# A change to a kernel

A Trainium2 kernel in raw Bass. Each change is traced through the code before it is run; then its result is given, and at the end why.

## The inputs

From the reference program:

~~~python
kernel_name = 'mk_metaformer_d1_conv_nchw512_r4_9ae4a3'
~~~

The reference program's inputs, by name, type and shape:

~~~text
x: float32 [16, 128, 48, 48]
L0_conv_norm_w: float32 [128]
L0_conv_norm_b: float32 [128]
L0_conv_fc1_w: float32 [128, 8]
L0_conv_fc1_b: float32 [8]
L0_conv_fc2_w: float32 [8, 128]
L0_conv_fc2_b: float32 [128]
L0_conv_Win: float32 [4, 32, 64]
L0_conv_conv_w: float32 [4, 32, 1, 3, 3]
L0_conv_conv_b: float32 [4, 32]
L0_conv_Wx: float32 [4, 10, 32]
L0_conv_Wdt: float32 [4, 32, 8]
L0_conv_dt_bias: float32 [4, 32]
L0_conv_A_log: float32 [4, 32, 1]
L0_conv_Dp: float32 [4, 32]
L0_conv_onorm_w: float32 [4, 32]
L0_conv_onorm_b: float32 [4, 32]
L0_conv_Wout: float32 [4, 32, 32]
L0_conv_proj_w: float32 [128, 128]
L0_conv_proj_b: float32 [128]
L0_conv_skip_scale: float32 [1]
L0_ffn_gate_weight: float32 [128, 16]
L0_ffn_w1: float32 [16, 128, 128]
L0_ffn_b1: float32 [16, 128]
L0_ffn_w2: float32 [16, 128, 128]
L0_ffn_b2: float32 [16, 128]
~~~

## The kernel

This version passes the check below. Parts that the changes do not touch are left out, as marked.

~~~python
from contextlib import ExitStack
import concourse.bass as bass
from concourse import mybir
ALU = mybir.AluOpType
ACT = mybir.ActivationFunctionType
AX_X = mybir.AxisListType.X
F32 = mybir.dt.float32
U32 = mybir.dt.uint32
I32 = mybir.dt.int32
F16 = mybir.dt.float16
BF16 = mybir.dt.bfloat16
B, C, HH, WW = 16, 128, 48, 48
L = HH * WW
KD = 4
DC = C // KD
E, DFF = 16, 128
CAP = L // E * 2
R1 = C // 16
TH = 3
TL = L // TH
CH = TL // 2
CR = CH // WW
TR = HH // TH
# ... lines 24 to 28 left out
TT = NT // TH
RW = C + E
SR, SG = 6, 3
SP_ = SR * E
BITS = 30
QD, RD = 16, 18
EG = 8
CHUNK = CAP // 3
# ... lines 37 to 49 stand in the diff
    return slice(t * TL, (t + 1) * TL)
def halves(ap):
    return ap.rearrange("p (a n) -> p a n", a=2)
def done(b, t=TH - 1):
    return b * TH + (t + 1)
def both(b, t=TH - 1):
# ... lines 56 to 60 left out
def build_program(nc, x, mats, vecs, fc1, gate, winx, convw, w1, b1, w2, b2, out):
# ... lines 62 to 64 left out
    with ExitStack() as keep:
        psum = keep.enter_context(nc.psum_tensor("psum", [128, 8, 512], F32))
        whole(nc, keep, psum, x, mats, vecs, fc1, gate, winx, convw, w1, b1, w2, b2, rows_dram, acc_dram, slots_dram, out)
class Program:
    at6 = at7 = n6 = n7 = 0
    def begin(self, s):
# ... lines 71 to 79 stand in the diff
    def bank7(self):
        self.n7 += 1
        return self.at7 + self.n7
    def nothing(self, *args):
        pass
    load = conv = u = z = zs = exp_tables = pre = clamp = soft = delta = du = decay = spread_b = spread_c = nothing
    dbu = scan = hc = dpu = fc1 = relu1 = fc2 = sex = se = nothing
    yc = sq2 = var2 = rstd2 = yn = g = cen1 = sq1 = var1 = rstd1 = xn = xs = stack = nothing
# ... lines 88 to 94 stand in the diff
    fetch = flip = flipped = put = nothing
IDLE = Program()
def first_norm(eng, b, par):
    eng.cen1(b, par, 0)
    eng.cen1(b, par, 1)
    eng.sq1(b, 0)
# ... lines 101 to 112 left out
    for t in range(TH):
        eng.xs(b, par, t)
    for t in range(TH):
        eng.stack(b, par, t)
def step(eng, s, par, mix=True, last=False, search=True, stream=True, older=True, first=False, fin=True):
    eng.begin(s)
    m = eng if mix else IDLE
    q = eng if search else IDLE
    f = eng if mix and not last else IDLE
    nxt, other = s + 1, 1 - par
    entered = [0] * E
    counted, summed = [], []
# ... lines 125 to 144 stand in the diff
                eng.gather(s, par, j + 2)
            entered[j] = eng.bank6()
            eng.turn(s, j, entered[j])
            eng.turned(s, j, entered[j])
    def leave(j, tables=True):
        if stream:
            settle()
            k = eng.bank7()
            eng.layer1(s, j, k, entered[j])
            eng.before(s, j, k)
            if j % 4 == 3:
                eng.gelu(s, j // 4, k)
                if tables and (mix or search):
                    eng.exp_tables()
        if (stream and j >= 4) or (older and j < 4):
            k = eng.bank6()
            eng.layer2(s, j, k)
            eng.weigh(s, j, k)
            eng.scatter(s, par, j, k)
    def unit(n):
        if fin:
            k = eng.bank6()
            eng.flip(s, n, k)
            eng.flipped(s, n, k)
            if n + 2 < FU:
                eng.fetch(s, n + 2)
            eng.put(s, n, k)
    def conv(first_part, end):
        for p in range(first_part, end):
            m.conv(s, p // 6, p % 6)
# ... lines 175 to 182 left out
    conv(0, 6)
    m.u(s, 0)
    k = q.bank7()
    q.affinity_turn(s, k)
    q.affinity_copy(s, k)
    q.affinity_rows(s)
# ... lines 189 to 379 stand in the diff
    m.sq3(s, 1, last)
# ... lines 381 to 437 stand in the diff
    enter(15)
    leave(15)
def image_steps(eng):
    begin_with = eng.begin
    begin_with(0)
    first_norm(eng, 0, 0)
# ... lines 444 to 451 left out
    step(eng, 15, 1, last=True)
# ... lines 453 to 455 left out
def whole(nc, ctx, psum, x, mats, vecs, fc1, gate, winx, convw, w1, b1, w2, b2, rows_dram, acc_dram, slots_dram, out):
    def sb(name, shape, dt=F32):
        return ctx.enter_context(nc.sbuf_tensor(name, shape, dt))
    m_all = sb("m_all", [128, len(MATS), 128])
    M = {n: m_all[:, i, :] for i, n in enumerate(MATS)}
# ... lines 461 to 470 left out
    X = [sb(f"X{i}", [128, L]) for i in range(2)]
    XS = [sb(f"XS{i}", [128, PL]) for i in range(2)]
    zsum = [sb(f"zsum{i}", [128, TH]) for i in range(2)]
# ... lines 474 to 481 left out
    DU = sb("DU", [128, L])
    stacks.append([buf[0:96, at:at + SL] for buf in (DH, DU) for at in (0, SL)])
    se1 = sb("se1", [R1, 1])
    sex = sb("sex", [128, 1])
    s1 = sb("s1", [128, 3])
    winxs = DU[0:96, 0:KD * DC].rearrange("p (k d) -> p k d", k=KD)
    convws = DU[0:96, 128:128 + KD * 3 * DC].rearrange("p (k j d) -> p k j d", k=KD, j=3)
    projw = DU[:, 512:640]
    b2s = DU[0:80, 640:768]
    b2t = DU[0:80, 768:896]
    ints = DU[:, 1024:1024 + SP_].bitcast(I32).rearrange("p (i e) -> p i e", e=E)
# ... lines 493 to 498 stand in the diff
    LG = sb("LG", [128, SG, SR, E])
    lgst = sb("lgst", [128, 2, SG, SR])
# ... lines 501 to 508 stand in the diff
    GT1, EQ1, P1, P2 = (hots[0:SP_, i * SG * 128:(i + 1) * SG * 128] for i in range(4))
    si, qd, rd = (sb(n, [128, SG, SR, E], I32) for n in ("si", "qd", "rd"))
    iota_q, iota_r = sb("iota_q", [128, QD], I32), sb("iota_r", [128, RD], I32)
    nval = sb("nval", [128, NT])
    OQ, ON = (hots[:, i * 768:i * 768 + 768].bitcast(F16).rearrange("p (i e q) -> p i e q", i=SR, e=E) for i in range(2))
    OR = hots[:, 1536:2400].bitcast(F16).rearrange("p (i e q) -> p i e q", i=SR, e=E)
    IX = sb("IX", [128, 2 * EG * RD])
    LR = sb("LR", [128, CHUNK])
    base = sb("base", [CHUNK, 1])
    IDX, IDA = ([sb(f"{n}{i}", [CHUNK, 48], U32) for i in range(2)] for n in ("IDX", "IDA"))
# ... lines 519 to 521 left out
    b2p = sb("b2p", [80, C], BF16)
    pick = sb("pick", [80, E], BF16)
    G = [sb(f"G{i}", [CHUNK, 3, RW]) for i in range(NG)]
    GT = sb("GT", [CHUNK, NH, 3])
    XG = [sb(f"XG{i}", [128, CAP]) for i in range(2)]
    PH = sb("PH", [128, NH, CAP])
# ... lines 528 to 534 stand in the diff
             "tokens_pe xt stats moments r4_ln rstd4 shifted lg_exp normed lg_sum lg_rec aff aff_rows "
             "searched hot hot_scaled indexed kept gelu "
             "bank6_pe bank6_clear bank7_pe bank7_clear "
             "pool_turn sp_turn acc_stored rows_stored slots_stored slots_loaded acc_added").split()
    S = {n: ctx.enter_context(nc.semaphore("m_" + n)) for n in names}
    x_loaded, gathered, fetched, put_done, stacked = (
        [ctx.enter_context(nc.semaphore(f"m_{n}{i}")) for i in range(c)]
        for n, c in (("x_loaded", 2), ("gathered", NG), ("fetched", 2), ("put", 2), ("stacked", TH)))
    block = ctx.enter_context(nc.Block())
    bank6, bank7 = psum[:, 6, :], psum[:, 7, :]
# ... lines 545 to 550 left out
    def _(sp):
        for dst, src in ((m_all[:], mats), (v_all[:], vecs), (fc1s[:], fc1), (gates[:], gate),
                         (winxs, winx), (convws[:, 0:2], convw[:, 0:2]), (b1s[:], b1)):
            sp.dma_start(dst, src).then_inc(S["consts"], 16)
        for j in range(3):
            for dx in range(3):
                sp.dma_start(convws[DC * j:DC * j + DC, 2:KD, dx, :],
                             convw[DC * dx:DC * dx + DC, 2:KD, j, :]).then_inc(S["consts"], 16)
        sp.dma_start(X[0][:], x[0]).then_inc(x_loaded[0], 16)
        sp.wait_ge(S["border_zero"], 5)
        for row in (0, 32, 64):
            sp.dma_start(b2s[row:row + E, :], b2).then_inc(S["consts"], 16)
        sp.dma_start(w1s[:], w1).then_inc(S["weights"], 16)
        sp.dma_start(w2s[:], w2).then_inc(S["weights"], 16)
        class Sync(Program):
# ... lines 566 to 586 left out
            def store_slots(self, s, k):
                sp.wait_ge(S["bank7_clear"], k)
                sp.dma_start(slots_dram[s - 1, 0:128 * 2 * EG * RD].rearrange("(p c) -> p c", p=128),
                             IX[:]).then_inc(S["slots_stored"], 16)
                wait(sp, S["slots_stored"], s * 16)
                own = slots_dram[s - 1].rearrange("(e o) -> e o", e=EG)[:, 0:QD * 2 * EG * RD].rearrange("e (q c) -> e q c", q=QD)
                for grp in range(2):
                    for c in range(3):
                        row, col = grp * 24 + c * EG, grp * EG * RD + c * (RD // 3)
                        sp.dma_start(LR[row:row + EG, :].rearrange("e (q r) -> e q r", q=QD),
                                     own[:, :, col:col + RD // 3]).then_inc(S["slots_loaded"], 16)
            def fetch(self, s, n):
                if n == 0:
                    wait(sp, S["acc_added"], (s - 2) * (48 * E))
                elif n >= 2:
                    wait(sp, S["bank6_pe"], self.at6 + self.n6)
# ... lines 603 to 610 left out
    def _(pool):
        for i in range(2):
            nc.gpsimd.memset(XS[i][:], 0.0).then_inc(S["border_zero"], 1)
        nc.gpsimd.memset(DU[0:80, 640:896], 0.0).then_inc(S["border_zero"], 1)
        nc.gpsimd.memset(base[:], float(L // 2)).then_inc(S["border_zero"], 1)
        nc.gpsimd.memset(LR[:], 0.0).then_inc(S["border_zero"], 1)
        nc.gpsimd.iota(iota_q[:], [[1, QD]], base=0, channel_multiplier=0).then_inc(S["ints"], 1)
        nc.gpsimd.iota(iota_r[:], [[QD, RD]], base=0, channel_multiplier=0).then_inc(S["ints"], 1)
# ... lines 619 to 625 stand in the diff
            def gather(self, s, par, j):
                img, of = (s - 2, par) if j < E else (s - 1, 1 - par)
                e = j % E
                wait(pool, S["indexed"], img + 1)
                wait(pool, S["rows_stored"], (img + 1) * 16)
                wait(pool, S["kept"], img * E + (e + 1 - NG))
# ... lines 632 to 637 left out
            def scatter(self, s, par, j, k):
# ... lines 639 to 644 left out
                for c in range(3):
                    col = e // EG * 24 + c * EG + e % EG
                    nc.gpsimd.indirect_dma_start(acc_dram, bass.IndirectOffsetOnAxis(IDA[of][:, col:col + 1], 0),
                                                 Y[e % NY][:, c, :], None, compute_op=ALU.add).then_inc(S["acc_added"], 16)
# ... lines 649 to 651 left out
    def _(act):
# ... lines 653 to 657 left out
        class Scalar(Program):
# ... lines 659 to 671 left out
            def zs(self, s, t):
                act.wait_ge(S["z_pe"], done(s, t))
                nc.scalar.activation(halves(ZS[:, third(t)]), slot(psum, t), ACT.Silu).then_inc(S["zs"], 1)
# ... lines 675 to 686 left out
            def sex(self, s, k):
                act.wait_ge(S["bank7_pe"], k)
                nc.scalar.activation(sex[:], bank7[:, 0:1], ACT.Exp, bias=fc2_neg, scale=-1.0).then_inc(S["bank7_clear"], 1)
            def sq2(self, s, t):
                act.wait_ge(S["yc_pe"], done(s, t))
                self.square(NORM2[t], t, "sq2")
            def rstd2(self, s, t):
                act.wait_ge(S["var2_pe"], done(s, t))
                self.rstd("ln2", 2, s, t, "rstd2", "eps_ln")
# ... lines 696 to 703 left out
            def xs(self, b, par, t):
                act.wait_ge(S["xn"], both(b))
                view = interior(par, t)
                nc.scalar.activation(view, view, ACT.Identity, bias=V["norm_b"],
                                     accum_out=zsum[par][:, t:t + 1]).then_inc(S["xs"], 1)
# ... lines 709 to 731 left out
            def affinity_copy(self, s, k):
                act.wait_ge(S["bank7_pe"], k)
                nc.scalar.activation(A[:], bank7[0:SP_, 0:SG * 128], ACT.Copy).then_inc(S["bank7_clear"], 1)
            def affinity_rows(self, s):
                wait(act, S["aff"], s)
                nc.scalar.activation(XT[:, :, C:RW].rearrange("p (i g) e -> p g i e", g=SG), LG[:], ACT.Copy).then_inc(S["aff_rows"], 1)
            def hot_scale(self, s, g):
                wait(act, S["hot"], (s - 1) * 6 + 2 * g + 2)
                for i in range(SR):
                    n = i * SG + g
                    last = nc.scalar.activation(ON[:, i], OQ[:, i], ACT.Copy, scale=nval[:, n:n + 1])
                last.then_inc(S["hot_scaled"], 1)
            def turned(self, s, j, k):
                act.wait_ge(S["bank6_pe"], k)
                nc.scalar.activation(XG[j % 2][:], bank6[:, 0:CAP], ACT.Copy).then_inc(S["bank6_clear"], 1)
                nc.scalar.activation(GT[:, j % NH, :], G[j % NG][:, :, C + j], ACT.Copy).then_inc(S["kept"], 1)
            def before(self, s, j, k):
                act.wait_ge(S["bank7_pe"], k)
                nc.scalar.activation(PH[:, j % NH, :], bank7[:, 0:CAP], ACT.Identity,
                                     bias=b1s[:, j:j + 1]).then_inc(S["bank7_clear"], 1)
            def gelu(self, s, n, k):
                act.wait_ge(S["bank7_clear"], k)
# ... lines 754 to 756 left out
                act.wait_ge(S["bank6_pe"], k)
                wait(act, put_done[n % 2], (s - 3) * 48 + n // 2 * 16)
                nc.scalar.activation(OT[n % 2][:], bank6[:, 0:3 * 128], ACT.Copy).then_inc(S["bank6_clear"], 1)
        image_steps(Scalar())
    @block.vector
# ... lines 762 to 768 stand in the diff
        v.tensor_scalar(fc2_neg, V["fc2_b"], -1.0, None, ALU.mult).then_inc(S["prep_vec"], 1)
        dve.wait_ge(S["prep_exp"], 1)
        v.tensor_scalar(a_neg, a_exp, -1.0, None, ALU.mult).then_inc(S["prep_vec"], 1)
        dve.wait_ge(S["prep_mm"], 4)
        v.tensor_copy(wdelta[:], psum[:, 0, 0:128]).then_inc(S["prep_done"], 1)
        v.tensor_copy(projc[:], psum[:, 2, 0:128]).then_inc(S["prep_done"], 1)
        v.tensor_tensor(proj_c, psum[:, 4, 0:1], V["proj_b"], ALU.add).then_inc(S["prep_done"], 1)
        v.tensor_copy(gatec[:], psum[:, 6, 0:E]).then_inc(S["prep_done"], 1)
        nd = S["tables_done"]
        v.tensor_copy(nval[:], token).then_inc(nd, 1)
        v.tensor_scalar(less, ints[0:SP_].rearrange("p i e -> p (i e)"), 0, None, ALU.is_lt).then_inc(nd, 1)
        dve.wait_ge(nd, 2)
        v.tensor_scalar(ints, ints, E - 1, None, ALU.bitwise_and).then_inc(nd, 1)
        dve.wait_ge(nd, 3)
        v.tensor_scalar(sums[:], ints[0:SP_].rearrange("p i e -> p (i e)"), 0, None, ALU.is_equal).then_inc(nd, 1)
        dve.wait_ge(nd, 4)
        v.tensor_tensor(before_it[:], sums[:], less, ALU.mult).then_inc(nd, 1)
# ... lines 786 to 791 stand in the diff
        dve.wait_ge(S["b2_parts"], 2)
        v.tensor_copy(b2p[32:64, :], b2t[32:64, :]).then_inc(S["b2_parts"], 1)
        v.tensor_copy(b2p[64:80, :], b2t[64:80, :]).then_inc(S["b2_parts"], 1)
        dve.wait_ge(S["b2_parts"], 4)
        v.tensor_tensor(b2s[64:80, :], b2t[64:80, :], b2p[64:80, :], ALU.subtract).then_inc(S["b2_parts"], 1)
        dve.wait_ge(S["b2_parts"], 5)
        v.tensor_copy(b2p[64:80, :], b2s[64:80, :]).then_inc(S["b2_parts"], 1)
        dve.wait_ge(nd, 7)
        dve.wait_ge(S["b2_parts"], 6)
        dve.wait_ge(S["prep_vec"], 6)
        dve.wait_ge(S["prep_done"], 4)
        dve.wait_ge(S["border_zero"], 5)
# ... lines 804 to 809 left out
        class Vector(Program):
            engine = dve
            def clamp(self, s, t):
                dve.wait_ge(S["pre_pe"], done(s, t))
                v.tensor_scalar(halves(CL[:, third(t)]), slot(psum, t), V["dt_bias"], SOFTPLUS_MAX,
                                ALU.add, ALU.min).then_inc(S["clamped"], 1)
# ... lines 816 to 822 left out
            def dbu(self, s, t):
                dve.wait_ge(S["bc_pe"], done(s, t))
                dve.wait_ge(S["du"], done(s, t))
                v.tensor_tensor(halves(DU[:, third(t)]), halves(DU[:, third(t)]), slot(psum, t),
                                ALU.mult).then_inc(S["dbu"], 1)
            def scan(self, s, t):
                dve.wait_ge(S["decay"], done(s, t))
                dve.wait_ge(S["dbu"], done(s, t))
                if t:
                    wait(dve, S["h"], done(s, t - 1))
                v.tensor_tensor_scan(DH[:, third(t)], CL[:, third(t)], DU[:, third(t)],
                                     DH[:, t * TL - 1:t * TL] if t else 0.0, ALU.mult, ALU.add).then_inc(S["h"], 1)
            def hc(self, s, t):
                dve.wait_ge(S["cc_pe"], done(s, t))
                dve.wait_ge(S["h"], done(s, t))
                v.tensor_tensor(halves(DU[:, third(t)]), halves(DH[:, third(t)]), slot(psum, t),
                                ALU.mult).then_inc(S["hc"], 1)
            def dpu(self, s, t):
                dve.wait_ge(S["hc"], done(s, t))
                v.scalar_tensor_tensor(DU[:, third(t)], U[:, third(t)], V["Dp"], DU[:, third(t)],
                                       ALU.mult, ALU.add).then_inc(S["dpu"], 1)
# ... lines 844 to 865 left out
            def xm_turned(self, s, par, t):
                dve.wait_ge(S["out_pe"], done(s, t))
                wait(dve, S["se_done"], s + 1)
                back = U[64:128].rearrange("p (h w) -> p w h", w=WW)[:, 16 * t:16 * t + 16, :]
                v.scalar_tensor_tensor(back.rearrange("p (a w) h -> p a w h", a=2),
                                       interior(par, t)[64:128].rearrange("p (a h) w -> p a h w", a=2),
                                       s1[64:128, 2:3], ps_rows(TAIL[t])[64:128], ALU.mult, ALU.mult).then_inc(S["xm_turned"], 1)
# ... lines 873 to 884 left out
            def stats(self, s, t):
                dve.wait_ge(S["xt"], done(s, t))
                for i in range(TT * t, TT * t + TT):
                    last = v.bn_stats(ST[:, i, :], XT[:, i, 0:C])
                last.then_inc(S["stats"], 1)
# ... lines 890 to 900 left out
            def lg_scale(self, s):
                wait(dve, S["rstd4"], s)
                v.tensor_tensor(LG[:], XT[:, :, C:RW].rearrange("p (i g) e -> p g i e", g=SG),
                                mom[:, 4].rearrange("p (i g) -> p g i", g=SG).unsqueeze(3).to_broadcast([128, SG, SR, E]),
                                ALU.mult).then_inc(S["shifted"], 1)
            def lg_shift(self, s):
                v.scalar_tensor_tensor(mom[:, 5], mom[:, 0], -0.5, mom[:, 4], ALU.mult, ALU.mult).then_inc(S["shifted"], 1)
# ... lines 908 to 910 left out
                v.tensor_tensor(LG[:], LG[:], lgst[:, 0].unsqueeze(3).to_broadcast([128, SG, SR, E]),
                                ALU.subtract).then_inc(S["shifted"], 1)
            def normalise(self, s, t):
                if t == 0:
                    wait(dve, S["acc_stored"], s * 16)
                for i in range(TT * t, TT * t + TT):
                    last = v.tensor_scalar(XT[:, i, 0:C], XT[:, i, 0:C], mom[:, 4, i:i + 1], mom[:, 5, i:i + 1],
                                           ALU.mult, ALU.add)
                last.then_inc(S["normed"], 1)
            def lg_norm(self, s):
                wait(dve, S["lg_exp"], s)
                v.tensor_reduce(lgst[:, 1], LG[:], AX_X, ALU.add).then_inc(S["lg_sum"], 1)
                wait(dve, S["lg_sum"], s)
                v.reciprocal(lgst[:, 1], lgst[:, 1]).then_inc(S["lg_rec"], 1)
                wait(dve, S["lg_rec"], s)
                v.tensor_tensor(LG[:], LG[:], lgst[:, 1].unsqueeze(3).to_broadcast([128, SG, SR, E]),
                                ALU.mult).then_inc(S["aff"], 1)
# ... lines 928 to 956 stand in the diff
                v.tensor_copy(ob[:, 0:4], bank7[0:SP_, 0:4]).then_inc(S["bank7_clear"], 1)
# ... lines 958 to 976 stand in the diff
                dve.wait_ge(S["bank7_clear"], k)
                v.tensor_scalar(qd[:], si[:], QD - 1, None, ALU.bitwise_and).then_inc(S["searched"], 1)
# ... lines 979 to 985 stand in the diff
                                iota_q[:].unsqueeze(1).unsqueeze(1).to_broadcast([128, SR, E, QD]),
                                ALU.is_equal).then_inc(S["hot"], 1)
                v.tensor_tensor(OR, rd[:, g].unsqueeze(3).to_broadcast([128, SR, E, RD]),
                                iota_r[:].unsqueeze(1).unsqueeze(1).to_broadcast([128, SR, E, RD]),
                                ALU.is_equal).then_inc(S["hot"], 1)
            def slots_sum(self, s, g, k):
                dve.wait_ge(S["bank7_pe"], k)
                if g == 0:
                    wait(dve, S["slots_stored"], (s - 1) * 16)
                    v.tensor_copy(IX[:], bank7[:, 0:2 * EG * RD]).then_inc(S["bank7_clear"], 1)
                else:
                    v.tensor_tensor(IX[:], bank7[:, 0:2 * EG * RD], IX[:], ALU.add).then_inc(S["bank7_clear"], 1)
            def columns(self, s, par, k):
                dve.wait_ge(S["bank7_pe"], k)
                wait(dve, S["acc_added"], (s - 2) * (48 * E))
                v.tensor_scalar(IDX[1 - par][:], bank7[0:CHUNK, 0:48], float(L // 2), None, ALU.add)
                v.tensor_scalar(IDA[1 - par][:], bank7[0:CHUNK, 0:48], base[:], None, ALU.add).then_inc(S["bank7_clear"], 1)
                dve.wait_ge(S["bank7_clear"], k)
                v.tensor_scalar(base[:], base[:], float(L), None, ALU.add).then_inc(S["indexed"], 1)
            def weigh(self, s, j, k):
# ... lines 1006 to 1009 left out
                v.tensor_tensor(Y[e % NY][:], bank6[0:CHUNK, 0:3 * C].rearrange("p (c n) -> p c n", c=3),
                                GT[:, e % NH, :].unsqueeze(2).to_broadcast([CHUNK, 3, C]),
                                ALU.mult).then_inc(S["bank6_clear"], 1)
        image_steps(Vector())
    @block.tensor
    def _(pe):
        mm = nc.tensor.matmul
        def full(ps, weights, src, at=0):
            for a in range(2):
                last = mm(psum[:, 2 * ps + a, 0:CH], weights, src[:, at + a * CH:at + (a + 1) * CH], start=True, stop=True)
# ... lines 1020 to 1031 left out
        class Tensor(Program):
            engine = pe
            def conv(self, s, t, part):
                a, dx = divmod(part, 3)
                if part == 0:
                    wait(pe, stacked[t], (s + 1) * (3 * KD * 16))
                    if t < 2:
                        wait(pe, S["xt"], s * TH + (t + 2 - TH))
                for k in range(KD):
                    img = stacks[t][k].rearrange("p (h w) -> p h w", w=PW)[:, :, dx:dx + WW]
                    last = mm(psum[32 * k:32 * k + 32, 2 * t + a, 0:CH], wconv[:, k, dx, :],
                              in_order(k, img, a), start=(dx == 0), stop=(dx == 2))
                if part == 5:
                    last.then_inc(S["conv_pe"], 1)
            def z(self, s, par, t, a):
                if a == 0:
                    pe.wait_ge(S["u"], done(s, t))
                for k in range(KD):
                    img = XS[par][:].rearrange("p (h w) -> p h w", w=PW)[:, 1:1 + HH, 1:1 + WW]
                    last = mm(psum[32 * k:32 * k + 32, 2 * t + a, 0:CH], M["WZ"][:, 32 * k:32 * k + 32],
                              in_order(k, img, 2 * t + a), start=True, stop=True)
                if a == 1:
                    last.then_inc(S["z_pe"], 1)
# ... lines 1055 to 1057 left out
            def fc1(self, s, par, k):
                wait(pe, S["bank7_clear"], k - 1)
                for n in range(TH):
                    last = mm(bank7[0:R1, 0:1], fc1s[:], zsum[par][:, n:n + 1], start=(n == 0), stop=(n == TH - 1))
                last.then_inc(S["bank7_pe"], 1)
            def fc2(self, s, k):
                wait(pe, S["bank7_clear"], k - 1)
                mm(bank7[:, 0:1], M["FC2"][0:R1], se1[:], start=True, stop=True).then_inc(S["bank7_pe"], 1)
# ... lines 1066 to 1068 left out
            def spread_c(self, s, t):
                pe.wait_ge(S["dbu"], done(s, t))
                full(t, M["WCC"], U, t * TL).then_inc(S["cc_pe"], 1)
            def yc(self, s, t):
                pe.wait_ge(S["dpu"], done(s, t))
                if t == 2:
                    pe.wait_ge(S["yn"], done(s, 0))
                full(NORM2[t], M["CEN32"], DU, t * TL).then_inc(S["yc_pe"], 1)
            def var2(self, s, t):
                pe.wait_ge(S["sq2"], done(s, t))
                if t == 0:
                    pe.wait_ge(S["hc"], done(s))
                else:
                    wait(pe, S["ln2"], done(s, t - 1))
                full(2, M["J32"], SQ[t % 2]).then_inc(S["var2_pe"], 1)
# ... lines 1084 to 1099 left out
            def mix_out(self, s, t, last_image):
# ... lines 1101 to 1108 left out
                for a in range(2):
                    for k in range(KD):
                        last = mm(psum[32 * k:32 * k + 32, 2 * TAIL[t] + a, 0:CH], M["WOUT"][:, 32 * k:32 * k + 32],
                                  in_order(k, seq, 2 * t + a), start=True, stop=True)
                last.then_inc(S["out_pe"], 1)
            def cen3(self, s, t):
                pe.wait_ge(S["xm_turned"], done(s))
# ... lines 1116 to 1123 left out
            def tokens(self, s, par, t):
                pe.wait_ge(S["x2"], done(s, t))
                for i in range(TT):
# ... lines 1127 to 1129 left out
                    last = mm(tile[:, C:RW], X[par][:, at:at + 128], gatec[:], start=True, stop=True)
                last.then_inc(S["tokens_pe"], 1)
            def affinity_turn(self, s, k):
                wait(pe, S["bank7_clear"], k - 1)
                wait(pe, S["aff"], s)
                for g in range(SG):
                    last = nc.tensor.transpose(bank7[0:SP_, g * 128:g * 128 + 128], LG[:, g].rearrange("p i e -> p (i e)"), M["IDENT"])
# ... lines 1137 to 1152 stand in the diff
                last.then_inc(S["bank7_pe"], 1)
            def slots_pe(self, s, g, k):
                wait(pe, S["bank7_clear"], k - 1)
                wait(pe, S["hot_scaled"], (s - 1) * 3 + (g + 1))
                for grp in range(2):
                    es = slice(grp * EG, grp * EG + EG)
                    for i in range(SR):
                        last = mm(bank7[:, grp * EG * RD:(grp + 1) * EG * RD], ON[:, i, es].rearrange("p e q -> p (e q)"),
                                  OR[:, i, es].rearrange("p e r -> p (e r)"), start=(i == 0), stop=(i == SR - 1))
                last.then_inc(S["bank7_pe"], 1)
            def slots_turn(self, s, k):
                wait(pe, S["bank7_clear"], k - 1)
                wait(pe, S["slots_loaded"], s * 96)
                nc.tensor.transpose(bank7[0:CHUNK, 0:128], LR[:], M["IDENT"]).then_inc(S["bank7_pe"], 1)
            def turn(self, s, j, k):
                wait(pe, S["bank6_clear"], k - 1)
                wait(pe, gathered[j % NG], (s - 2) * (E // NG * 48) + (j // NG + 1) * 48)
                for c in range(3):
                    last = nc.tensor.transpose(bank6[:, c * CHUNK:(c + 1) * CHUNK], G[j % NG][:, c, 0:C],
                                               M["IDENT"][0:CHUNK, 0:CHUNK])
                last.then_inc(S["bank6_pe"], 1)
            def layer1(self, s, j, k, turned):
                wait(pe, S["bank7_clear"], k - 1)
                pe.wait_ge(S["bank6_clear"], turned)
                mm(bank7[:, 0:CAP], w1s[:, j, :], XG[j % 2][:], start=True, stop=True).then_inc(S["bank7_pe"], 1)
            def layer2(self, s, j, k):
# ... lines 1179 to 1183 left out
                for c in range(3):
                    last = mm(bank6[0:CHUNK, c * C:(c + 1) * C], PH[:, e % NH, c * CHUNK:(c + 1) * CHUNK], w2s[:, e, :],
                              start=False, stop=(c == 2))
                last.then_inc(S["bank6_pe"], 1)
            def flip(self, s, n, k):
                wait(pe, S["bank6_clear"], k - 1)
                wait(pe, fetched[n % 2], (s - 3) * 48 + (n // 2 + 1) * 16)
                for c in range(3):
                    last = nc.tensor.transpose(bank6[:, c * 128:c * 128 + 128], FT[n % 2][:, c, :], M["IDENT"])
                last.then_inc(S["bank6_pe"], 1)
        image_steps(Tensor())
def kernel(**inputs):
# ... lines 1196 to 1250 left out
    args = [nc.dram_tensor("in_" + n, a.shape, mybir.dt.from_np(a.dtype), kind="ExternalInput").ap()
# ... lines 1252 to 1256 left out
~~~

## The check

Each version is built for the chip and then run in the instruction-level simulator with its race detector on. The run must end, and the outputs must be finite and agree with the reference within bounds. A version can fail by a data race, a semaphore race, a deadlock, NaN or inf, wrong values, a read of memory that it has not written, or a refusal by the build. The simulator fills memory that was never written with NaN and refuses most reads of bytes that still belong to an earlier tile.

## Change 1, to the kernel above

~~~diff
--- before.py
+++ after.py
@@ -37,13 +37,19 @@
 DIAG = QD * EG * RD * 2 + RD
 NG, NH, NY = 4, 8, 4
 FU = 6
-SEARCH_OPS = 2 * BITS + 11
+ROUNDS = BITS // 2
+SEARCH_OPS = 3 * ROUNDS + 11
 MATS = ["J128", "CEN128", "CEN32", "J32", "IDENT", "WZ", "WXT", "WDTT", "WB", "WCC", "WOUT", "PROJ", "FC2"]
 VECS = ["norm_w", "norm_b", "conv_b", "dt_bias", "A_log", "Dp", "onorm_w", "onorm_b", "proj_b", "fc1_b", "fc2_b",
         "skip", "eps_in", "eps_ln"]
 def wait(eng, semaphore, value):
     if not isinstance(value, int) or value > 0:
         eng.wait_ge(semaphore, value)
+def digit_shift(r):
+    return BITS - 2 - 2 * r - 20
+def shifted_eight(r):
+    by, word = digit_shift(r), 130 << 23
+    return (word << by) % 2 ** 32 if by >= 0 else word >> -by
 def slot(psum, s):
     return psum[:, 2 * s:2 * s + 2, 0:CH]
 def third(t):
@@ -71,9 +77,9 @@
         self.n6 = self.n7 = 0
         if isinstance(s, int):
             self.at6 = 0 if s < 3 else 560 if s == 17 else 598 if s == 18 else 38 * s - 86
-            self.at7 = (0, 2, 41)[s] if s < 3 else 864 if s == 17 else 880 if s == 18 else 55 * s - 69
+            self.at7 = (0, 2, 26)[s] if s < 3 else 624 if s == 17 else 640 if s == 18 else 40 * s - 54
         else:
-            self.at6, self.at7 = s * 38 - 86, s * 55 - 69
+            self.at6, self.at7 = s * 38 - 86, s * 40 - 54
     def bank6(self):
         self.n6 += 1
         return self.at6 + self.n6
@@ -88,7 +94,7 @@
     mix_out = xm_turned = xm = cen3 = sq3 = var3 = rstd3 = proj = pr = x2 = nothing
     tokens = xt = stats = store_acc = moments = rstd4 = nothing
     lg_scale = lg_shift = lg_exp = normalise = lg_norm = store_rows = nothing
-    affinity_turn = affinity_copy = affinity_rows = begin_search = count = total = decide = nothing
+    affinity_turn = affinity_copy = affinity_rows = begin_search = count = ahead = total = decide = nothing
     above = cross = bases = ranks = places = places_turn = digits = nothing
     hot = hot_scale = slots_pe = slots_sum = store_slots = slots_turn = columns = nothing
     gather = turn = turned = layer1 = before = gelu = layer2 = weigh = scatter = nothing
@@ -125,20 +131,16 @@
     def settle():
         if summed:
             q.decide(s, *summed.pop())
-    def sra():
-        srb()
+    def ra():
         settle()
-        n = counted[-1] + 1 if counted else 0
-        if n < BITS:
+        n = len(counted)
+        if n < ROUNDS:
+            counted.append(n)
             q.count(s, n)
-            counted.append(n)
-            counted.append(n)
-    def srb():
-        if len(counted) > 1:
-            n = counted.pop()
-            counted[:] = [n]
-            summed.append((n, q.bank7()))
-            q.total(s, *summed[0])
+            q.ahead(s, n)
+    def rb():
+        summed.append((counted[-1], q.bank7()))
+        q.total(s, *summed[0])
     def enter(j):
         if stream:
             if j + 2 < E or search:
@@ -189,191 +191,189 @@
     q.begin_search(s, k)
     enter(0)
     q.normalise(s, 0)
-    sra()
+    ra()
     conv(6, 8)
-    srb()
+    rb()
     leave(0)
     q.normalise(s, 1)
-    sra()
+    ra()
     conv(8, 10)
-    srb()
-    enter(1)
+    rb()
     q.normalise(s, 2)
     q.store_rows(s, par)
-    sra()
+    enter(1)
+    ra()
     conv(10, 12)
     m.u(s, 1)
-    srb()
-    sra()
+    rb()
     leave(1)
+    ra()
     conv(12, 14)
-    srb()
-    sra()
+    rb()
+    ra()
+    conv(14, 16)
+    rb()
     enter(2)
-    conv(14, 16)
-    srb()
-    sra()
-    leave(2)
+    ra()
     conv(16, 18)
     m.u(s, 2)
-    srb()
-    sra()
+    rb()
+    leave(2)
+    ra()
+    m.z(s, par, 0, 0)
+    m.z(s, par, 0, 1)
+    m.zs(s, 0)
+    rb()
     enter(3)
-    for t in range(TH):
-        m.z(s, par, t, 0)
-        srb()
-        sra()
-        m.z(s, par, t, 1)
-        m.zs(s, t)
-    srb()
+    ra()
+    m.z(s, par, 1, 0)
+    m.z(s, par, 1, 1)
+    m.zs(s, 1)
+    rb()
+    ra()
+    m.z(s, par, 2, 0)
+    m.z(s, par, 2, 1)
+    m.zs(s, 2)
+    rb()
     leave(3, False)
     m.exp_tables()
     for t in range(TH):
-        sra()
+        ra()
         m.pre(s, t)
         m.clamp(s, t)
         m.soft(s, t)
-        srb()
+        rb()
     settle()
     k = m.bank7()
     m.fc1(s, par, k)
     m.relu1(s, k)
-    sra()
     enter(4)
-    srb()
+    ra()
     m.delta(s, 0)
     m.du(s, 0)
     m.decay(s, 0)
+    rb()
     m.spread_b(s, 0)
-    sra()
+    settle()
+    k = m.bank7()
+    m.fc2(s, k)
+    m.sex(s, k)
     m.delta(s, 1)
     m.du(s, 1)
     m.decay(s, 1)
     m.dbu(s, 0)
-    srb()
     leave(4)
+    ra()
     m.spread_c(s, 0)
     m.spread_b(s, 1)
-    k = m.bank7()
-    m.fc2(s, k)
-    m.sex(s, k)
+    rb()
     m.scan(s, 0)
-    sra()
     m.delta(s, 2)
     m.du(s, 2)
     m.decay(s, 2)
-    srb()
     m.dbu(s, 1)
     enter(5)
+    ra()
     m.spread_c(s, 1)
     m.spread_b(s, 2)
+    rb()
     m.hc(s, 0)
     m.dpu(s, 0)
-    sra()
     m.yc(s, 0)
     m.sq2(s, 0)
     m.scan(s, 1)
-    srb()
     leave(5)
+    settle()
+    q.above(s)
+    m.dbu(s, 2)
+    kc = q.bank7()
+    q.cross(s, kc)
+    m.spread_c(s, 2)
+    m.hc(s, 1)
+    m.dpu(s, 1)
+    q.bases(s, kc)
+    m.yc(s, 1)
+    m.sq2(s, 1)
+    m.scan(s, 2)
+    enter(6)
+    q.ranks(s)
+    m.hc(s, 2)
+    m.var2(s, 0)
+    m.rstd2(s, 0)
+    m.dpu(s, 2)
+    leave(6)
     if fin:
         eng.fetch(s, 0)
         eng.fetch(s, 1)
-    m.dbu(s, 2)
-    sra()
-    m.spread_c(s, 2)
-    m.hc(s, 1)
-    m.dpu(s, 1)
-    m.yc(s, 1)
-    m.sq2(s, 1)
-    srb()
-    enter(6)
-    m.scan(s, 2)
-    sra()
-    m.hc(s, 2)
-    m.var2(s, 0)
-    srb()
-    m.rstd2(s, 0)
-    m.dpu(s, 2)
-    leave(6)
-    sra()
     m.se(s, k)
+    q.places(s)
+    kp = q.bank7()
+    q.places_turn(s, kp)
     m.yn(s, 0)
     m.yc(s, 2)
-    srb()
+    q.digits(s, kp)
     m.g(s, 0)
     m.var2(s, 1)
-    sra()
     m.sq2(s, 2)
     m.rstd2(s, 1)
-    unit(0)
-    srb()
-    sra()
     enter(7)
+    q.hot(s, 0)
+    q.hot_scale(s, 0)
     m.yn(s, 1)
     f.cen1(nxt, other, 0)
-    srb()
     m.g(s, 1)
     m.var2(s, 2)
-    sra()
     f.sq1(nxt, 0)
     m.rstd2(s, 2)
     leave(7)
-    srb()
-    sra()
-    unit(1)
-    srb()
+    kg = [q.bank7()]
+    q.slots_pe(s, 0, kg[0])
+    q.slots_sum(s, 0, kg[0])
     m.yn(s, 2)
     f.cen1(nxt, other, 1)
-    sra()
     m.g(s, 2)
     f.var1(nxt, 0)
-    srb()
+    q.hot(s, 1)
     f.sq1(nxt, 1)
     f.rstd1(nxt, 0)
-    while counted[-1:] != [BITS - 1] or len(counted) > 1:
-        sra()
-        srb()
+    q.hot_scale(s, 1)
     enter(8)
-    settle()
-    q.above(s)
     f.xn(nxt, other, 0)
-    k = q.bank7()
-    q.cross(s, k)
     f.cen1(nxt, other, 2)
     f.var1(nxt, 1)
-    q.bases(s, k)
-    q.ranks(s)
     f.sq1(nxt, 2)
     f.rstd1(nxt, 1)
     leave(8)
-    q.places(s)
+    kg.append(q.bank7())
+    q.slots_pe(s, 1, kg[1])
+    q.slots_sum(s, 1, kg[1])
+    unit(0)
     f.xn(nxt, other, 1)
     m.mix_out(s, 0, last)
     f.var1(nxt, 2)
-    k = q.bank7()
-    q.places_turn(s, k)
     f.rstd1(nxt, 2)
     enter(9)
-    q.digits(s, k)
+    m.xm_turned(s, par, 0)
     f.xn(nxt, other, 2)
     m.mix_out(s, 1, last)
     m.mix_out(s, 2, last)
-    leave(9)
-    unit(2)
-    m.xm_turned(s, par, 0)
-    q.hot(s, 0)
-    q.hot_scale(s, 0)
+    q.hot(s, 2)
+    q.hot_scale(s, 2)
     for t in range(TH):
         f.xs(nxt, other, t)
+    leave(9)
+    unit(1)
+    m.xm_turned(s, par, 1)
+    m.xm_turned(s, par, 2)
+    kg.append(q.bank7())
+    q.slots_pe(s, 2, kg[2])
+    q.slots_sum(s, 2, kg[2])
+    q.store_slots(s, kg[2])
     for t in range(TH):
         f.stack(nxt, other, t)
-    m.xm_turned(s, par, 1)
-    m.xm_turned(s, par, 2)
     enter(10)
     m.xm(s, par, 0)
     m.cen3(s, 0)
-    kg = [q.bank7()]
-    q.slots_pe(s, 0, kg[0])
     m.sq3(s, 0, last)
     m.xm(s, par, 1)
     m.cen3(s, 1)
@@ -381,57 +381,46 @@
     m.xm(s, par, 2)
     m.cen3(s, 2)
     m.var3(s, 0)
-    q.slots_sum(s, 0, kg[0])
-    q.hot(s, 1)
+    leave(10)
     m.rstd3(s, 0)
-    q.hot_scale(s, 1)
     m.sq3(s, 2, last)
-    leave(10)
     m.var3(s, 1)
     m.proj(s, 0)
+    unit(2)
     m.rstd3(s, 1)
     enter(11)
     m.var3(s, 2)
-    kg.append(q.bank7())
-    q.slots_pe(s, 1, kg[1])
     m.pr(s, 0)
     m.x2(s, par, 0)
     m.proj(s, 1)
     m.rstd3(s, 2)
+    leave(11)
     m.tokens(s, par, 0)
     m.xt(s, 0)
-    q.slots_sum(s, 1, kg[1])
-    q.hot(s, 2)
-    q.hot_scale(s, 2)
-    leave(11)
     m.pr(s, 1)
     m.x2(s, par, 1)
     m.proj(s, 2)
+    enter(12)
+    m.stats(s, 0)
     m.tokens(s, par, 1)
     m.xt(s, 1)
-    enter(12)
-    kg.append(q.bank7())
-    q.slots_pe(s, 2, kg[2])
+    k = q.bank7()
+    q.slots_turn(s, k)
+    q.columns(s, par, k)
     m.pr(s, 2)
     m.x2(s, par, 2)
+    leave(12)
     m.tokens(s, par, 2)
     m.xt(s, 2)
-    q.slots_sum(s, 2, kg[2])
-    q.store_slots(s, kg[2])
-    leave(12)
     unit(3)
-    m.stats(s, 0)
+    m.stats(s, 1)
     enter(13)
-    m.stats(s, 1)
     m.store_acc(s)
-    leave(13)
-    unit(4)
     m.stats(s, 2)
     m.moments(s)
     m.rstd4(s)
-    k = q.bank7()
-    q.slots_turn(s, k)
-    q.columns(s, par, k)
+    unit(4)
+    leave(13)
     enter(14)
     unit(5)
     leave(14)
@@ -493,6 +482,7 @@
     less = DU[0:SP_, 1152:1152 + SP_]
     pairs = DU[:, 1280:1280 + E].bitcast(I32)
     token = DU[:, 1312:1312 + NT].bitcast(I32)
+    fours = DU[0:SP_, 1344:1348].bitcast(I32)
     XT = sb("XT", [128, NT, RW])
     ST = sb("ST", [128, NT, 6])
     mom = sb("mom", [128, 6, NT])
@@ -501,8 +491,9 @@
     A = sb("A", [SP_, SG * 128])
     sums = sb("sums", [SP_, SP_], F16)
     before_it = sb("before_it", [SP_, SP_], F16)
-    thr, drop = sb("thr", [SP_, 1], U32), sb("drop", [SP_, 1], U32)
-    cnt = sb("cnt", [SP_, 1], F16)
+    cand, nextc, digit = sb("cand", [SP_, 4], U32), sb("nextc", [SP_, 4], U32), sb("digit", [SP_, 1])
+    bits, over = sb("bits", [SP_, ROUNDS + 1, 4], U32), sb("over", [SP_, 11])
+    cnt = sb("cnt", [SP_, 11], F16)
     cc = sb("cc", [SP_, 2], F16)
     ob = sb("ob", [SP_, 5])
     hots = sb("hots", [128, 2 * 768 + 864])
@@ -528,7 +519,7 @@
     Y = [sb(f"Y{i}", [CHUNK, 3, C]) for i in range(NY)]
     FT = [sb(f"FT{i}", [128, 3, C]) for i in range(2)]
     OT = [sb(f"OT{i}", [128, 3 * 128]) for i in range(2)]
-    names = ("consts ints prep_exp prep_vec prep_mm prep_done border_zero b2_parts tables_done weights "
+    names = ("consts ints prep_exp prep_vec prep_mm prep_done border_zero b2_parts tables_done bits_made weights "
              "cen1_pe sq1 var1_pe ln1 rstd1 xn xs conv_pe u z_pe zs "
              "pre_pe clamped sp_exp sp_ln delta decay bc_pe du dbu cc_pe h hc dpu se_add se_done "
              "yc_pe sq2 var2_pe ln2 rstd2 yn g out_pe xm_turned xm cen3_pe sq3 var3_pe ln3 rstd3 proj_pe pr x2 "
@@ -619,7 +610,8 @@
         nc.gpsimd.iota(ints, [[-E, SR], [-1, E]], base=0, channel_multiplier=1).then_inc(S["ints"], 1)
         nc.gpsimd.iota(pairs, [[-1, E]], base=0, channel_multiplier=1).then_inc(S["ints"], 1)
         nc.gpsimd.iota(token, [[128, NT]], base=-(L // 2), channel_multiplier=1).then_inc(S["ints"], 1)
-        pool.wait_ge(S["ints"], 5)
+        nc.gpsimd.iota(fours, [[1, 4]], base=0, channel_multiplier=0).then_inc(S["ints"], 1)
+        pool.wait_ge(S["ints"], 6)
         pool.wait_ge(S["border_zero"], 5)
         class Gather(Program):
             engine = pool
@@ -762,7 +754,7 @@
     def _(dve):
         v = nc.vector
         dve.wait_ge(S["consts"], 16 * 19)
-        dve.wait_ge(S["ints"], 5)
+        dve.wait_ge(S["ints"], 6)
         for dx in range(3):
             v.tensor_tensor(wconv[:, :, dx, :], winxs, convws[:, :, dx, :], ALU.mult).then_inc(S["prep_vec"], 1)
         v.tensor_scalar(projw, M["PROJ"], V["norm_w"], None, ALU.mult).then_inc(S["prep_vec"], 1)
@@ -786,6 +778,11 @@
         v.tensor_scalar(pairs, pairs, 31, None, ALU.bitwise_and).then_inc(nd, 1)
         dve.wait_ge(nd, 6)
         v.tensor_scalar(pick[:], pairs[0:80], 0, None, ALU.is_equal).then_inc(nd, 1)
+        for r in range(ROUNDS + 1):
+            v.tensor_scalar(bits[:, r], fours, float(2 ** (BITS - 2 - 2 * r)) if r < ROUNDS else 0.0,
+                            float(shifted_eight(r - 1)) if r else 0.0, ALU.mult, ALU.add).then_inc(S["bits_made"], 1)
+        v.memset(cnt[:, 3:11], CAP).then_inc(S["bits_made"], 1)
+        dve.wait_ge(S["bits_made"], ROUNDS + 2)
         v.tensor_copy(b2p[:], b2s).then_inc(S["b2_parts"], 1)
         dve.wait_ge(S["b2_parts"], 1)
         v.tensor_tensor(b2t, b2s, b2p[:], ALU.subtract).then_inc(S["b2_parts"], 1)
@@ -928,29 +925,33 @@
             def step_of(self, s, n):
                 return (s - 1) * SEARCH_OPS + n
             def begin_search(self, s, k):
-                v.memset(thr[:], 2 ** (BITS - 1)).then_inc(S["searched"], 1)
+                v.tensor_copy(cand[:], bits[:, 0]).then_inc(S["searched"], 1)
                 dve.wait_ge(S["bank7_clear"], k)
             def count(self, s, n):
-                wait(dve, S["searched"], self.step_of(s, 2 * n + 1))
-                v.tensor_scalar(GT1, A[:], thr[:].bitcast(F32), 0.0, ALU.is_ge, ALU.add,
-                                accum_out=cnt[:]).then_inc(S["searched"], 1)
+                wait(dve, S["searched"], self.step_of(s, 3 * n + 1))
+                for i in range(3):
+                    last = v.tensor_scalar(GT1, A[:], cand[:, i + 1:i + 2].bitcast(F32), 0.0, ALU.is_ge, ALU.add,
+                                           accum_out=cnt[:, i:i + 1])
+                last.then_inc(S["searched"], 1)
+            def ahead(self, s, n):
+                v.tensor_tensor(nextc[:], bits[:, n + 1], cand[:, 0:1].to_broadcast([SP_, 4]),
+                                ALU.bitwise_xor).then_inc(S["searched"], 1)
             def decide(self, s, n, k):
-                bit = BITS - 1 - n
                 dve.wait_ge(S["bank7_pe"], k)
-                v.tensor_scalar(drop[:], bank7[0:SP_, 0:1], float(CAP), float(2 ** bit), ALU.is_lt,
-                                ALU.mult).then_inc(S["bank7_clear"], 1)
+                v.tensor_scalar(over[:], bank7[0:SP_, 0:11], float(CAP), 0.0, ALU.is_ge, ALU.add,
+                                accum_out=digit[:]).then_inc(S["bank7_clear"], 1)
                 dve.wait_ge(S["bank7_clear"], k)
-                if bit:
-                    v.scalar_tensor_tensor(thr[:], thr[:], 2 ** (bit - 1), drop[:], ALU.bitwise_or,
-                                           ALU.bitwise_xor).then_inc(S["searched"], 1)
-                else:
-                    v.tensor_tensor(thr[:], thr[:], drop[:], ALU.bitwise_xor).then_inc(S["searched"], 1)
+                wait(dve, S["searched"], self.step_of(s, 3 * n + 3))
+                by = digit_shift(n)
+                v.scalar_tensor_tensor(cand[:], digit[:].bitcast(U32).to_broadcast([SP_, 4]), abs(by), nextc[:],
+                                       ALU.logical_shift_left if by >= 0 else ALU.logical_shift_right,
+                                       ALU.bitwise_xor).then_inc(S["searched"], 1)
             def above(self, s):
-                n = 2 * BITS + 1
+                n = 3 * ROUNDS + 1
                 wait(dve, S["searched"], self.step_of(s, n))
-                v.tensor_scalar(GT1, A[:], thr[:].bitcast(F32), 0.0, ALU.is_gt, ALU.add,
+                v.tensor_scalar(GT1, A[:], cand[:, 0:1].bitcast(F32), 0.0, ALU.is_gt, ALU.add,
                                 accum_out=cc[:, 0:1]).then_inc(S["searched"], 1)
-                v.tensor_scalar(EQ1, A[:], thr[:].bitcast(F32), 0.0, ALU.is_equal, ALU.add,
+                v.tensor_scalar(EQ1, A[:], cand[:, 0:1].bitcast(F32), 0.0, ALU.is_equal, ALU.add,
                                 accum_out=cc[:, 1:2]).then_inc(S["searched"], 1)
             def bases(self, s, k):
                 dve.wait_ge(S["bank7_pe"], k)
@@ -958,19 +959,19 @@
                 dve.wait_ge(S["bank7_clear"], k)
                 v.tensor_tensor(ob[:, 4:5], ob[:, 1:2], ob[:, 2:3], ALU.add).then_inc(S["searched"], 1)
             def ranks(self, s):
-                n = 2 * BITS + 4
+                n = 3 * ROUNDS + 4
                 wait(dve, S["searched"], self.step_of(s, n))
                 v.tensor_tensor_scan(P1, GT1, GT1, ob[:, 0:1], ALU.add, ALU.max).then_inc(S["searched"], 1)
                 v.tensor_tensor_scan(P2, EQ1, EQ1, ob[:, 4:5], ALU.add, ALU.max).then_inc(S["searched"], 1)
             def places(self, s):
-                n = 2 * BITS + 6
+                n = 3 * ROUNDS + 6
                 wait(dve, S["searched"], self.step_of(s, n))
                 v.tensor_tensor(P1, P1, GT1, ALU.mult).then_inc(S["searched"], 1)
                 v.tensor_tensor(P2, P2, EQ1, ALU.mult).then_inc(S["searched"], 1)
                 wait(dve, S["searched"], self.step_of(s, n + 2))
                 v.tensor_tensor(P1, P1, P2, ALU.add).then_inc(S["searched"], 1)
             def digits(self, s, k):
-                n = 2 * BITS + 9
+                n = 3 * ROUNDS + 9
                 dve.wait_ge(S["bank7_pe"], k)
                 v.tensor_scalar(si[:].rearrange("p g i e -> p (g i e)"), bank7[:, 0:SG * SP_], -1.0, None,
                                 ALU.add).then_inc(S["bank7_clear"], 1)
@@ -979,7 +980,7 @@
                 v.tensor_scalar(rd[:], si[:], 8191 - (QD - 1), None, ALU.bitwise_and).then_inc(S["searched"], 1)
             def hot(self, s, g):
                 if g == 0:
-                    wait(dve, S["searched"], self.step_of(s, 2 * BITS + 11))
+                    wait(dve, S["searched"], self.step_of(s, 3 * ROUNDS + 11))
                 else:
                     wait(dve, S["hot_scaled"], (s - 1) * 3 + g)
                 v.tensor_tensor(OQ, qd[:, g].unsqueeze(3).to_broadcast([128, SR, E, QD]),
@@ -1137,16 +1138,16 @@
                 last.then_inc(S["bank7_pe"], 1)
             def total(self, s, n, k):
                 wait(pe, S["bank7_clear"], k - 1)
-                wait(pe, S["searched"], (s - 1) * SEARCH_OPS + (2 * n + 2))
-                mm(bank7[0:SP_, 0:1], sums[:], cnt[:], start=True, stop=True).then_inc(S["bank7_pe"], 1)
+                wait(pe, S["searched"], (s - 1) * SEARCH_OPS + (3 * n + 2))
+                mm(bank7[0:SP_, 0:11], sums[:], cnt[:], start=True, stop=True).then_inc(S["bank7_pe"], 1)
             def cross(self, s, k):
                 wait(pe, S["bank7_clear"], k - 1)
-                wait(pe, S["searched"], (s - 1) * SEARCH_OPS + (2 * BITS + 3))
+                wait(pe, S["searched"], (s - 1) * SEARCH_OPS + (3 * ROUNDS + 3))
                 mm(bank7[0:SP_, 0:2], before_it[:], cc[:], start=True, stop=True)
                 mm(bank7[0:SP_, 2:4], sums[:], cc[:], start=True, stop=True).then_inc(S["bank7_pe"], 1)
             def places_turn(self, s, k):
                 wait(pe, S["bank7_clear"], k - 1)
-                wait(pe, S["searched"], (s - 1) * SEARCH_OPS + (2 * BITS + 9))
+                wait(pe, S["searched"], (s - 1) * SEARCH_OPS + (3 * ROUNDS + 9))
                 for g in range(SG):
                     last = nc.tensor.transpose(bank7[:, g * SP_:g * SP_ + SP_], P1[:, g * 128:g * 128 + 128],
                                                M["IDENT"][0:SP_, 0:SP_])
~~~

### Trace

1. Hunks in order.
 - Constants: `ROUNDS = 15`, `SEARCH_OPS = 3*15+11 = 56`, `digit_shift`, `shifted_eight`. `at7` is renumbered.
 - Stub `ahead`; `ra`/`rb` replace `sra`/`srb`.
 - `step` is reordered: search, slots, units, stats, `fc2`, `xm_turned`, `columns`.
 - SBUF: `fours` in DU columns 1344:1348, plus `cand`, `nextc`, `digit`, `bits`, `over`, and `cnt` at 11 columns. New semaphore `bits_made`.
 - Pool: sixth iota, `ints` waits go to 6. Vector prep: `bits`, memset of `cnt[:, 3:11]`.
 - Vector `begin_search`, `count`, `ahead`, `decide`, `above`, and offsets in `ranks`, `places`, `digits`, `hot`.
 - PE: `total` with 11 columns; `cross` and `places_turn` offsets.

2. Is the digit encoding right? `cnt[:, 3:11]` is CAP = 288. Each total over SR = 6 rows is 1728, so eight `is_ge` results are always 1. The accumulator is therefore 8, 9, 10 or 11, with patterns 0x41000000, 0x41100000, 0x41200000 and 0x41300000. The digit sits in bits 20 and 21. Shifting by `8-2n` puts it at bits 28-2n and 29-2n. The constant part is `shifted_eight(n)`, present in `bits[:, n+1]`, and the xor removes it. Encoding closes.

3. Does the addition in `bits` carry or round? The constant has bits 38-2n and 32-2n (those above 31 dropped). `fours` contributes bits 26-2n and 27-2n. Nothing overlaps, and the span is 13 bits, exact in fp32.
 - n=0: constant 0, candidates q*2^26.
 - n=1: 0x40000000 + q*2^24.
 - n=4: 0x41000000 + q*2^18.
 - n=13: shift right 18 gives 4160, candidates +0..3, digit at bits 2 and 3.
 - n=14: right shift 20 gives 1040, multiplier 0, digit at bits 0 and 1.
 All values stay under 2^31. The final `cand[:, 0]` is the 30-bit threshold.

4. Operand legality. The shift and xor are both bit ops on U32, with an integer immediate as the old `bitwise_or` had. The Trainium skill's scalar-operand page says raw-bit mode keeps 32-bit patterns and logical shifts exact. `over` and `digit` are F32, and the one PSUM tensor input is `bank7[0:96, 0:11]`. `cnt` stays F16; each count is at most SG*128 = 384, exact. `bits[:, 0]` copies multiples of 2^28, exact even through fp32.

5. Who writes first? `fours` is written by the sixth iota; the Vector waits `ints` 6. It lies past `token` (1312:1330) in a 2304-column DU, clear of `convws` (128:512) and the memset (640:896). `bits_made` gets 16 from r=0..15 plus 1 from the memset = 17 = `ROUNDS + 2`. `nextc` is written by `ahead` before each `decide`; `cnt[:, 0:3]` by `count` before `total`.

6. Search semaphore. Begin gives 1. Round 0: `count` waits 1, raises to 2; `ahead` to 3; `decide` waits 3, raises to 4. Round 7: waits 22, then 23, 24, 25. Round 14: waits 43, then 44, 45, 46. `above` waits 46, gives 48; `cross` waits 48. `bases` 49; `ranks` waits 49, gives 51; `places` waits 51, 53, gives 54; `places_turn` waits 54; `digits` gives 56; `hot` waits 56. PE waits 3n+2 while `ahead` may add another; both come from one in-order queue, and `ahead` touches nothing `total` reads.

7. Could the three `count` instructions race on GT1? They write the same scratch with no wait between, reading `A` and different `cand` columns, and accumulate into different `cnt` columns. Nothing reads GT1 before `above`, which waits. The VectorE page says the next op does not start until the pipe empties and warns only about a read after a write. ScalarE/VectorE queues are strict FIFO. Write after write stays in order; whether the race detector wants a wait there is the residual doubt.

8. Do the rounds number 15? Three early ones, two between `leave(1)` and `enter(2)`, one before `leave(2)`, three around z, three in the `pre` loop, three around delta and spread = 15. Each `ra` has its `rb`. A pending total is settled before each other bank7 allocation: `leave`, the explicit settle before `fc1`, before `fc2`, and by `leave(5)` or the next settle before `cross`. With stream off, `settle()` itself still stands before `q.above`.

9. Bank7 counts. Per step: affinity 1, totals 15, fc1, fc2, cross, places, three slots, slots_turn = 24; with stream +16 = 40. Step 1: 2+24 = 26. Step 2: 26+40 = 66 = 40*3-54. Step 16: 586+38 = 624, since mix is off. Then 640. All match.

10. `fc2` moved earlier: it waits `bank7_clear` k-1, which is at least fc1's number, so `relu1` is covered. `k` still names fc2's number when `m.se(s, k)` is reached, since `kc`, `kp` and `kg` are separate names.

11. Reused `hots`. OQ covers GT1 and EQ1, ON covers P1 and P2. `hot(0)` waits 56, after `places`. ON is scaled after `digits`, which waited for `places_turn`. `hot(1)` follows `slots_sum(0)`, which waited bank7_pe, so PE has finished with OR and ON; `hot(2)` likewise after `slots_sum(1)`.

12. `xm_turned(0)` now precedes `mix_out(1)` in the shared order, and it writes `U[64:128]`. Does `mix_out` still read U? The lines naming `seq` are left out. In the old step with no stream nothing on the Vector engine between `mix_out(2)` and `xm_turned(0)` waited for PE past `out_pe` of t=0, so the printed order gave no protection there either. No printed line shows a conflict.

13. `columns` moved before `leave(12)`. It waits `acc_added` (s-2)*768, scatters issued by `leave(3)`, and its `indexed` still precedes `enter(14)`, which gathers image s-1. `slots_turn` waits `s*96` from six loads issued after `leave(9)`. `fetch` follows `leave(6)`; units 0..5 each occur once, so bank6 totals are unchanged. Stats(0) follows xt(0), stats(1) follows xt(1). No wait points at something issued later.

14. Forecast. Encoding, counts and ordering agree. The riskiest new access is the triple write of GT1, closed by the Vector queue's order and by `above`'s `wait(dve, S["searched"], self.step_of(s, n))`. The unseen `seq` lines add a little doubt. A pass is expected; a data race would be the first failure otherwise.

Verdict before the run: it passes the check (chance of passing: 80 in 100).

### Result

The version failed with a data race.

~~~text
RaceCondition: Single-core race (core 0)
WRITE(hots) without proper synchronization with prior op WRITE(hots) which is DVE instruction #132, but this WRITE is only synchronized with DVE instructions through #125.
Prior Instruction I-6963 : DVE TensorScalarPtr wait:S[m_searched]>=1 out=[dt.float32@hots_set:[[2400, 96], [1, 384]], dt.float16@cnt_set:[[11, 96], [1, 1]]] in=[dt.float32@A_set:[[384, 96], [1, 384]], dt.float32@cand_set+1:[[4, 96], [1, 1]], 0] op0=AluOpType.is_ge reverse0=False op1=AluOpType.add reverse1=False apply_transpose=False is_tensor_scalar_addr=False is_scalar_tensor_tensor=False is_tensor_tensor_scan=False negate_second_output=False 
Current Instruction I-6964 : DVE TensorScalarPtr out=[dt.float32@hots_set:[[2400, 96], [1, 384]], dt.float16@cnt_set+1:[[11, 96], [1, 1]]] in=[dt.float32@A_set:[[384, 96], [1, 384]], dt.float32@cand_set+2:[[4, 96], [1, 1]], 0] op0=AluOpType.is_ge reverse0=False op1=AluOpType.add reverse1=False apply_transpose=False is_tensor_scalar_addr=False is_scalar_tensor_tensor=False is_tensor_tensor_scan=False negate_second_output=False 
~~~

## Trying a fix

Step 7 raised this pair but closed it on queue order. The message names two instructions of one `count`: prior I-6963, DVE #132, writes hots columns 0:384 and cnt column 0; current I-6964 writes the same 384 columns and cnt column 1. Only I-6963 carries `searched>=1`, and I-6964 is synchronized only through #125. The change's `for i in range(3)` repeats `GT1` as output with no wait between. A repair must separate the three scratch outputs or order them. EQ1 and P1 are the next two 384-column ranges, dead until `above` and `ranks`, so separate outputs need no new semaphore count. The next round's `count` waits for `decide`, which waited for the last of the three. The printed `above` and `columns` already use distinct outputs.

~~~diff
--- before.py
+++ after.py
@@ -931,5 +931,5 @@
                 wait(dve, S["searched"], self.step_of(s, 3 * n + 1))
                 for i in range(3):
-                    last = v.tensor_scalar(GT1, A[:], cand[:, i + 1:i + 2].bitcast(F32), 0.0, ALU.is_ge, ALU.add,
+                    last = v.tensor_scalar((GT1, EQ1, P1)[i], A[:], cand[:, i + 1:i + 2].bitcast(F32), 0.0, ALU.is_ge, ALU.add,
                                            accum_out=cnt[:, i:i + 1])
                 last.then_inc(S["searched"], 1)
~~~

The three outputs become disjoint in hots and cnt, so no write pair is left inside a round; across rounds `searched` orders them. P1 lies in ON, but `slots_sum` of group 2 waited for the last matmuls that read ON in the previous step. No count or space changes. The remaining risk is a second fault hidden by this early stop, in the reordered mixing, the slot work or the digit arithmetic. A pass is expected. Chance of passing: 79 in 100.

The patched version passed the check.

The run confirms that with three separate outputs the race is gone and the whole check passes, the regrouped search and reordered step included; it was not run on a chip. The patch cures the fault: the overlap itself is removed, with no wait or count added and no part of the change given up. It does spend `EQ1` and `P1` as scratch during the rounds. No printed line shows another place to mend.

## Why change 1 failed

The deciding rule comes from the message: overlapping writes by two Vector instructions need synchronization between them, and the order of the queue is not accepted.

Before the change, one `count` instruction stood behind each wait on `searched`, so no second write to `GT1` fell inside a round.

On a chip this pair does no harm: no instruction reads `GT1` until `above` has waited and overwritten it, so the bytes are dead whichever write lands last. The Trainium skill's VectorE page gives a stale-read hazard between instructions with no wait, and its PSUM page a strict FIFO. The repair therefore removes a real overlap of dead bytes.

The trace in hindsight. Step 7 went wrong. It found the exact place, "They write the same scratch with no wait between", then closed it with "Write after write stays in order", and step 14 repeated that as "closed by the Vector queue's order". That argues from the chip's order. It also quotes the VectorE page short: the page adds that a next instruction which is not held starts earlier, and it warns of a hang as well as of a stale read. The check also has a race detector, and step 7 left its rule as "the residual doubt" without testing it.

The printed code gave a weak hint: in `places`, `P1` is rewritten only after `step_of(s, n + 2)`, though that instruction also reads `P1` and `P2` and needs the wait for that alone. The other Vector loops that carry only one `last.then_inc`, such as `stats` and `normalise`, write a different slice each trip. Among the Vector loops, `count` is the one that repeats its output.

The wait in `above`, also offered as the closing line, orders `above`'s own overwrite of `GT1` after the rounds, and not the three writes among themselves. The recounts in steps 5, 6, 8 and 9 hold: 17 for `bits_made`, 56 search operations, 15 rounds, 40 bank7 uses per full step.

To carry over. When one signalled Vector instruction becomes a loop that signals only on `last`, check that every output of every trip is disjoint or that a wait or an explicit drain orders the overlapping writes, the unused main output beside an `accum_out` included: the race detector counts writes to dead scratch, and the Vector queue's order does not satisfy it.
